# A change to a kernel

A Trainium2 kernel in Tile for eight cores. Each change is traced through the code before it is run; then its result is given, and at the end why.

## The inputs

From the reference program:

~~~python
kernel_name = 'mk_sandwich_d1_jaxref_r8_cef3d3'
~~~

The reference program's inputs, by name, type and shape, before any split over the cores:

~~~text
L0_attn_u: bfloat16 [16, 256, 128]
L0_attn_k: bfloat16 [128, 1024]
L0_attn_skip: bfloat16 [128]
L0_ffn_ew: bfloat16 [6, 3]
L0_ffn_act_w: bfloat16 [6]
L0_ffn_We: bfloat16 [20, 128, 128]
L0_ffn_be: bfloat16 [20, 128]
L0_ffn_Wq: bfloat16 [6, 128, 128]
L0_ffn_Wk: bfloat16 [6, 128, 128]
L0_ffn_Wv: bfloat16 [6, 128, 128]
L0_ffn_Wo: bfloat16 [6, 128, 128]
L0_ffn_ln_g: bfloat16 [128]
L0_ffn_ln_b: bfloat16 [128]
~~~

## The kernel

This version passes the check below.

~~~python
import numpy as np
from concourse import mybir
from concourse.masks import make_identity
F32 = mybir.dt.float32
BF = mybir.dt.bfloat16
F16 = mybir.dt.float16
AX = mybir.AxisListType
OP = mybir.AluOpType
AF = mybir.ActivationFunctionType
NL = 6
QSRC, KSRC, VSRC, EQ, EK, EV = [], [], [], [], [], []
_l = 0
for _c in range(NL):
    _n = min(_c + 1, 5)
    QSRC.append(_c - 1)
    KSRC.append(_c - _n)
    VSRC.append(_c - _n + _n // 2)
    EQ.append(_l + _n - 1)
    EK.append(_l)
    EV.append(_l + _n // 2)
    _l += _n
USED = sorted(set(EQ + EK + EV))
def input_shard_spec():
    return {"L0_attn_u": (("core_a", "core_b", "hbm"), None, None)}
def _tables():
    s = np.arange(128)[:, None].astype(np.float64)
    f = np.arange(128)[None, :].astype(np.float64)
    th = 2 * np.pi * (4 * f + 1) * s / 512.0
    fwd = np.concatenate([np.cos(th), np.sin(th)], axis=1)
    inv = np.concatenate([np.cos(th).T, np.sin(th).T], axis=1) / 128.0
    mask = np.zeros((128, 2))
    mask[(np.arange(128) // 16) % 2 == 0, 0] = 1.0
    mask[(np.arange(128) // 16) % 2 == 1, 1] = 1.0
    return (np.ascontiguousarray(fwd, dtype=np.float32), np.ascontiguousarray(inv, dtype=np.float32),
            np.ascontiguousarray(mask, dtype=np.float32))
def kernel(tc, ins, outs):
    nc = tc.nc
    out = outs[0]
    u, kin, skip = ins["L0_attn_u"], ins["L0_attn_k"], ins["L0_attn_skip"]
    V, S, G, PE = nc.vector, nc.scalar, nc.gpsimd, nc.tensor
    fwd_np, inv_np, mask_np = _tables()
    with (
        tc.sbuf_pool(name="const", bufs=1) as cp,
        tc.sbuf_pool(name="work", bufs=2) as wp,
        tc.psum_pool(name="ps", bufs=3) as pm,
        tc.psum_pool(name="pss", bufs=5) as pss,
    ):
        def ct(shape, dt, name):
            return cp.tile(shape, dt, name=name)
        def ps(dt=F32, n=512):
            return pm.tile([128, n], dt, name="m")
        ub = ct([128, 4, 128], BF, "ub")
        kb, skb = ct([128, 256], BF, "kb"), ct([128, 128], BF, "skb")
        fwd_d, inv_d, mask_d = (nc.inline_tensor(t, n) for t, n in ((fwd_np, "dft_fwd"), (inv_np, "dft_inv"), (mask_np, "head_mask")))
        fwd, inv = ct([128, 2, 128], F32, "fwd"), ct([128, 2, 128], F32, "inv")
        wqb, wkb, wvb, wob = (ct([128, NL, 128], BF, n) for n in ("wqb", "wkb", "wvb", "wob"))
        web = ct([128, 20, 128], BF, "web")
        sc_in = ct([128, 24], BF, "sc_in")
        mask = ct([128, 2], F32, "mask")
        beb = ct([20, 128], BF, "beb")
        gbc, bbc = ct([128, 128], BF, "gbc"), ct([128, 128], BF, "bbc")
        we = ins["L0_ffn_We"]
        nc.scalar.dma_start(out=kb[:], in_=kin[:, 0:256])
        nc.scalar.dma_start(out=skb[:], in_=skip[:].partition_broadcast(128))
        nc.sync.dma_start(out=ub[:], in_=u.rearrange("b (t p) d -> p (b t) d", p=128))
        nc.sync.dma_start(out=fwd[:], in_=fwd_d[:, :].rearrange("p (a b) -> p a b", a=2))
        nc.sync.dma_start(out=sc_in[:, 0:18], in_=ins["L0_ffn_ew"][:, :].rearrange("a b -> (a b)").partition_broadcast(128))
        nc.sync.dma_start(out=sc_in[:, 18:24], in_=ins["L0_ffn_act_w"][:].partition_broadcast(128))
        nc.sync.dma_start(out=inv[:], in_=inv_d[:, :].rearrange("p (a b) -> p a b", a=2))
        nc.sync.dma_start(out=web[:, 0:7, :], in_=we[0:7].rearrange("e d f -> d e f"))
        nc.sync.dma_start(out=wqb[:], in_=ins["L0_ffn_Wq"].rearrange("e d f -> d e f"))
        nc.sync.dma_start(out=wkb[:], in_=ins["L0_ffn_Wk"].rearrange("e d f -> d e f"))
        nc.sync.dma_start(out=wvb[:], in_=ins["L0_ffn_Wv"].rearrange("e d f -> d e f"))
        nc.sync.dma_start(out=beb[:], in_=ins["L0_ffn_be"][:, :])
        nc.sync.dma_start(out=mask[:], in_=mask_d[:, :])
        nc.sync.dma_start(out=web[:, 8:20, :], in_=we[8:20].rearrange("e d f -> d e f"))
        nc.sync.dma_start(out=wob[:], in_=ins["L0_ffn_Wo"].rearrange("e d f -> d e f"))
        nc.sync.dma_start(out=gbc[:], in_=ins["L0_ffn_ln_g"][:].partition_broadcast(128))
        nc.sync.dma_start(out=bbc[:], in_=ins["L0_ffn_ln_b"][:].partition_broadcast(128))
        ET = mybir.EngineType
        order = tc.manual_schedule(engines={ET.PE, ET.Activation, ET.DVE, ET.Pool})
        order.__enter__()
        nc.scalar.preload_act_table_set("natural_log_exp_and_others")
        id32, idb, idh = ct([128, 128], F32, "id32"), ct([128, 128], BF, "idb"), ct([128, 128], F16, "idh")
        warm = ct([128, 512], BF, "warm")
        V.memset(warm[:], 0.0)
        make_identity(nc, id32[:])
        eps = ct([128, 2], F32, "eps")
        V.memset(eps[:, 0:1], 1e-5)
        V.memset(eps[:, 1:2], 1e-6)
        vh = []
        for i in range(4):
            h = ct([128, 2, 8, 17], F16, f"vh{i}")
            V.memset(h[:, :, :, 16:17], 1.0)
            vh.append(h)
        def sps():
            return pss.tile([128, 2, 256], F32, name="s")
        def warm_up(n):
            x = sps()
            for _ in range(n):
                PE.matmul(x[:], lhsT=warm[:, 0:128], rhs=warm[:], start=True, stop=True)
        warm_up(6)
        V.tensor_copy(idb[:], id32[:])
        V.tensor_copy(idh[:], id32[:])
        def stats(srcs):
            n = len(srcs)
            st = wp.tile([128, n, 6], F32, name="ln_st", bufs=4)
            mv = wp.tile([128, n, 2], F32, name="ln_mv", bufs=4)
            for i, s in enumerate(srcs):
                V.bn_stats(st[:, i, :], s)
            for i in range(n):
                V.bn_aggr(mv[:, i, :], st[:, i, :])
            return mv
        def rstd_start(mv, i_eps, n):
            l = wp.tile([128, n], F32, name="rs_l", bufs=4)
            r = wp.tile([128, n], F32, name="rs_r", bufs=4)
            S.activation(l[:], mv[:, :, 1], AF.Ln, bias=eps[:, i_eps:i_eps + 1])
            S.activation(r[:], l[:], AF.Exp, scale=-0.5)
            return r
        def newton(mv, r, i_eps, n, split=False):
            v = wp.tile([128, n], F32, name="rs_v")
            a = wp.tile([128, n], F32, name="rs_a")
            r2 = wp.tile([128, n], F32, name="rs_r2")
            V.tensor_scalar(v[:], mv[:, :, 1], 1e-6 if i_eps else 1e-5, -0.5, OP.add, OP.mult)
            yield
            V.tensor_tensor(a[:], r[:], r[:], OP.mult)
            if split:
                yield
            V.tensor_tensor(a[:], a[:], v[:], OP.mult)
            if split:
                yield
            V.scalar_tensor_tensor(r2[:], a[:], 1.5, r[:], OP.add, OP.mult)
            return r2
        kT = ct([128, 2, 128], F32, "kT")
        p = ps(BF, 1024)
        for t in range(2):
            PE.transpose(p[:, t * 128:(t + 1) * 128], kb[:, t * 128:(t + 1) * 128], idb[:])
        xn = ct([128, 2, 2, 128], F32, "xn")
        def first_norm(b):
            mv = stats([ub[:, 2 * b + t, :] for t in range(2)])
            yield
            r = rstd_start(mv, 0, 2)
            yield
            r = yield from newton(mv, r, 0, 2, split=b == 1)
            if b == 0:
                for t in range(2):
                    V.tensor_scalar(xn[:, b, t, :], ub[:, 2 * b + t, :], mv[:, t, 0:1], r[:, t:t + 1], OP.subtract, OP.mult)
            else:
                yield
                nmr = wp.tile([128, 2], F32, name="nmr")
                V.scalar_tensor_tensor(nmr[:], mv[:, :, 0], -1.0, r[:], OP.mult, OP.mult)
                for t in range(2):
                    S.activation(xn[:, b, t, :], ub[:, 2 * b + t, :], AF.Identity, scale=r[:, t:t + 1], bias=nmr[:, t:t + 1])
        def steps(g, n):
            for _ in range(n):
                next(g, None)
        first = [first_norm(0), first_norm(1)]
        steps(first[0], 2)
        warm_up(2)
        V.tensor_copy(kT[:].rearrange("p t d -> p (t d)"), p[:, 0:256])
        steps(first[0], 9)
        steps(first[1], 1)
        kc, ks = sps(), sps()
        PE.matmul(ks[:, 0, :], lhsT=fwd[:, 1, :], rhs=kT[:], start=True, stop=True)
        PE.matmul(kc[:, 0, :], lhsT=fwd[:, 0, :], rhs=kT[:], start=True, stop=True)
        kf = ct([128, 5, 128], F32, "kfilt")
        S.copy(kf[:, 1, :], ks[:, 0, 0:128])
        V.tensor_tensor(kf[:, 0, :], kc[:, 0, 0:128], skb[:], OP.add)
        steps(first[1], 1)
        V.tensor_tensor(kf[:, 2, :], kc[:, 0, 128:256], kf[:, 1, :], OP.add)
        V.tensor_tensor(kf[:, 4, :], ks[:, 0, 128:256], kf[:, 0, :], OP.subtract)
        steps(first[1], 2)
        V.tensor_scalar(kf[:, 3, :], kf[:, 4, :], -1.0, None, OP.mult)
        steps(first[1], 1)
        sc = ct([128, 24], F32, "sc")
        G.tensor_copy(sc[:], sc_in[:])
        ew = sc[:, 0:18].rearrange("p (c j) -> p c j", j=3)
        sq, so = ct([128, NL], F32, "sq"), ct([128, NL], F32, "so")
        G.tensor_tensor(sq[:], ew[:, :, 0], ew[:, :, 1], OP.mult)
        G.tensor_scalar(sq[:], sq[:], 0.25, None, OP.mult)
        G.tensor_tensor(so[:], ew[:, :, 2], sc[:, 18:24], OP.mult)
        weT = ct([128, len(USED), 128], BF, "weT")
        wix = {e: i for i, e in enumerate(USED)}
        Aq, Akv = ct([128, NL, 128], F32, "Aq"), ct([128, NL, 2, 128], F32, "Akv")
        Ak, Av = Akv[:, :, 0, :], Akv[:, :, 1, :]
        Bn, Wo = ct([128, NL, 128], F32, "Bn"), ct([128, NL, 128], F32, "Wo")
        def we_transpose(i0, n):
            p = ps(BF, 1024)
            for j, e in enumerate(USED[i0:i0 + n]):
                PE.transpose(p[:, j * 128:(j + 1) * 128], web[:, e, :], idb[:])
            return lambda: S.copy(weT[:, i0:i0 + n, :].rearrange("p a b -> p (a b)"), p[:, 0:128 * n])
        def composite(c):
            p = ps()
            for j, (e, w) in enumerate(((EQ[c], wqb), (EK[c], wkb), (EV[c], wvb))):
                PE.matmul(p[:, j * 128:(j + 1) * 128], lhsT=weT[:, wix[e], :], rhs=w[:, c, :], start=True, stop=True)
            def evac():
                S.copy(Akv[:, c, :, :].rearrange("p a b -> p (a b)"), p[:, 128:384])
                S.activation(Aq[:, c, :], p[:, 0:128], AF.Identity, scale=sq[:, c:c + 1])
            return evac
        def bn_weight(c):
            G.tensor_scalar(Bn[:, c, :], web[:, EQ[c], :], ew[:, c, 0:1], None, OP.mult)
        def wo_weight(c):
            G.tensor_scalar(Wo[:, c, :], wob[:, c, :], so[:, c:c + 1], None, OP.mult)
        x0 = ct([128, 2, 2, 128], F32, "x0")
        X = []
        def forward(b):
            x = (sps(), sps())
            for i in range(2):
                PE.matmul(x[i][:, 0, :], lhsT=fwd[:, i, :], rhs=xn[:, b, :, :], start=True, stop=True)
                S.copy(x0[:, b, i, :], x[i][:, 0, 0:128])
            X.append([v[:, 0, :].rearrange("p (t d) -> p t d", t=2) for v in x])
            for i, x, f in ((0, 0, 2), (2, 0, 4), (1, 1, 3), (3, 1, 2)):
                G.tensor_tensor(qx[i][:, b, :], x0[:, b, x, :], kf[:, f, :], OP.mult)
        def product(b, i, x, f):
            V.tensor_tensor(pr[i][:, b, :, :], X[b][x], kf[:, f, :].unsqueeze(1).to_broadcast([128, 2, 128]), OP.mult)
        def combine(E, b, i):
            d, op = ((pa, OP.subtract), (pb, OP.add))[i]
            E.tensor_tensor(d[:, b, :, :], pr[2 * i][:, b, :, :], pr[2 * i + 1][:, b, :, :], op)
        yp = {}
        def inverse_1(b):
            if b == 0:
                yp[b, 1], yp[b, 0] = sps()[:, 0, 0:128], ps()[:, 0:128]
            else:
                x = sps()
                yp[b, 1], yp[b, 0] = x[:, 0, 0:128], x[:, 0, 128:256]
            for n, (i, x) in enumerate(((0, 0), (1, 2), (0, 1), (1, 3))):
                PE.matmul(yp[b, 1], lhsT=inv[:, i, :], rhs=qx[x][:, b, :], start=n == 0, stop=False)
        def inverse_2(b):
            for t in (1, 0):
                for i, x in ((0, pa), (1, pb)):
                    PE.matmul(yp[b, t], lhsT=inv[:, i, :], rhs=x[:, b, t, :], start=t == 0 and i == 0, stop=i == 1)
        pr = [ct([128, 2, 2, 128], F32, f"pr{i}") for i in range(4)]
        qx = [ct([128, 2, 128], F32, f"qx{i}") for i in range(4)]
        pa, pb = ct([128, 2, 2, 128], F32, "pa"), ct([128, 2, 2, 128], F32, "pb")
        PROD = ((0, 0, 0), (2, 0, 1), (1, 1, 1), (3, 1, 0))
        forward(0)
        product(0, *PROD[0])
        steps(first[1], 1)
        product(0, *PROD[1])
        steps(first[1], 9)
        for q in PROD[2:]:
            product(0, *q)
        inverse_1(0)
        combine(V, 0, 0)
        combine(V, 0, 1)
        forward(1)
        inverse_2(0)
        for q in PROD[0:3]:
            product(1, *q)
        combine(V, 1, 0)
        bq, bv, bn = ct([128, NL], F32, "bq"), ct([128, NL], F32, "bv"), ct([128, NL], F32, "bn")
        be0, beT = ct([128, NL], F32, "be0"), ct([128, 20], BF, "beT")
        x1, nn = ct([128, 4, 128], F32, "x1"), ct([128, 4, 128], F32, "nn")
        nT = {c: ct([128, 4, 128], F32, f"nT{c + 1}") for c in range(-1, NL)}
        def residual(b):
            mv = stats([yp[b, 1], yp[b, 0]])
            r = rstd_start(mv, 0, 2)
            yield
            yc = wp.tile([128, 2, 128], F32, name="yc")
            for t in range(2):
                V.tensor_scalar(yc[:, t, :], yp[b, t], mv[:, 1 - t, 0:1], None, OP.subtract)
            r = yield from newton(mv, r, 0, 2)
            for t in range(2):
                V.scalar_tensor_tensor(x1[:, 2 * b + t, :], yc[:, t, :], r[:, 1 - t:2 - t], ub[:, 2 * b + t, :], OP.mult, OP.add)
            yield
            mv = stats([x1[:, 2 * b + t, :] for t in range(2)])
            r = rstd_start(mv, 0, 2)
            yield
            r = yield from newton(mv, r, 0, 2)
            for t in range(2):
                V.tensor_scalar(nn[:, 2 * b + t, :], x1[:, 2 * b + t, :], mv[:, t, 0:1], r[:, t:t + 1], OP.subtract, OP.mult)
            yield
            p = ps()
            for t in range(2):
                PE.transpose(p[:, t * 128:(t + 1) * 128], nn[:, 2 * b + t, :], id32[:])
            yield
            S.copy(nT[-1][:, 2 * b:2 * b + 2, :], p[:, 0:256].rearrange("p (d t) -> p t d", t=2))
        kms, vls, cur, state = {}, {}, {}, {}
        def key_proj(c, b, p):
            PE.matmul(p[:, 0:256], lhsT=Ak[:, c, :], rhs=nT[KSRC[c]][:, 2 * b:2 * b + 2, :], start=True, stop=True)
            state["k", c, b] = p
        def key_evac(c, b):
            kf = wp.tile([128, 256], F32, name="kf")
            S.copy(kf[:], state["k", c, b][:, 0:256])
            if (c, b) == (0, 0):
                kms[c, b] = kf
                return
            m = wp.tile([128, 2, 256], F32, name="km", bufs=4)
            for e in range(2):
                G.tensor_scalar(m[:, e, :], kf[:], mask[:, e:e + 1], None, OP.mult)
            kms[c, b] = m
        def query_mask(t):
            qm = wp.tile([128, 2, 128], F32, name="qm")
            for e in range(2):
                V.tensor_scalar(qm[:, e, :], state[t]["q"][:], mask[:, e:e + 1], None, OP.mult)
            state[t]["qm"] = qm
        def val_proj(c, b, p):
            for kt in range(2):
                PE.matmul(p[:, kt * 128:(kt + 1) * 128], lhsT=nT[VSRC[c]][:, 2 * b + kt, :], rhs=Av[:, c, :], start=True, stop=True)
            state["v", c, b] = p
        def val_evac(c, b):
            vf_ = wp.tile([128, 256], F32, name="vf_")
            S.copy(vf_[:], state["v", c, b][:, 0:256])
            v4 = vf_[:].rearrange("p (s h d) -> p s h d", s=2, h=8)
            hi = vh[(2 * c + b) % 4]
            lo = wp.tile([128, 2, 8, 16], F16, name="vl", bufs=4)
            for kt in range(2):
                G.tensor_copy(hi[:, kt, :, 0:16], v4[:, kt, :, :])
                G.tensor_tensor(lo[:, kt, :, :], v4[:, kt, :, :], hi[:, kt, :, 0:16], OP.subtract)
            vls[c, b] = (hi, lo)
        def query(t, p):
            c, s = divmod(t, 4)
            PE.matmul(p[:, 256:384], lhsT=Aq[:, c, :], rhs=nT[c - 1][:, s, :], start=True, stop=True)
            state[t] = {"qp": p}
        def query_evac(t):
            qT = wp.tile([128, 128], F32, name="qT", bufs=3)
            S.activation(qT[:], state[t]["qp"][:, 256:384], AF.Identity, bias=bq[:, t // 4:t // 4 + 1])
            state[t]["q"] = qT
        def scores(t):
            c, s = divmod(t, 4)
            st, m = state[t], kms[c, s // 2]
            st["s"] = []
            for i in range(4):
                r = slice(32 * i, 32 * i + 32)
                x = pss.tile([128, 2, 256], F32, name="s")
                if t < 2:
                    for e in range(2):
                        PE.matmul(x[:, e, :], lhsT=st["qm"][r, e, :], rhs=m[r, :], start=True, stop=True)
                else:
                    PE.matmul(x[:], lhsT=st["q"][r, :], rhs=m[r, :, :], start=True, stop=True)
                st["s"].append(x)
            st["mx"] = wp.tile([128, 4, 2], F32, name="mx", bufs=4)
            st["p"] = wp.tile([128, 8, 256], F16, name="pt", bufs=3)
            st["pT"] = wp.tile([128, 16, 128], F16, name="pT", bufs=3)
        def rowmax(t, i):
            st = state[t]
            V.tensor_reduce(st["mx"][:, i, :], st["s"][i][:], AX.X, OP.max, negate=True)
        def expo(t, i):
            st = state[t]
            for e in range(2):
                S.activation(st["p"][:, 2 * i + e, :], st["s"][i][:, e, :], AF.Exp, bias=st["mx"][:, i, e:e + 1])
        def ptr(t, g):
            st = state[t]
            p = ps(F16, 1024)
            for j in range(8):
                h, kt = 4 * g + j // 2, j % 2
                PE.transpose(p[:, j * 128:(j + 1) * 128], st["p"][:, h, kt * 128:(kt + 1) * 128], idh[:])
            st["tp", g] = p
        def pevac(t, g, a=0, n=8):
            st = state[t]
            V.tensor_copy(st["pT"][:, 8 * g + a:8 * g + a + n, :].rearrange("p a b -> p (a b)"), st["tp", g][:, 128 * a:128 * (a + n)])
        def attnv(t, g):
            c, s = divmod(t, 4)
            st = state[t]
            hi, lo = vls[c, s // 2]
            if g == 0:
                st["av"] = ps()
            av = st["av"][:, 0:136].rearrange("p (h d) -> p h d", h=8)
            for h in range(4 * g, 4 * g + 4):
                for kt in range(2):
                    w = st["pT"][:, 2 * h + kt, :]
                    PE.matmul(av[:, h, :], lhsT=w, rhs=hi[:, kt, h, :], start=kt == 0, stop=False, skip_group_check=True)
                    PE.matmul(av[:, h, 0:16], lhsT=w, rhs=lo[:, kt, h, :], start=False, stop=kt == 1, skip_group_check=True)
        def norm(t):
            st = state[t]
            av = st["av"][:, 0:136].rearrange("p (h d) -> p h d", h=8)
            rs = wp.tile([128, 8, 1], F32, name="rs")
            V.reciprocal(rs[:], av[:, :, 16:17])
            cx = wp.tile([128, 8, 16], F32, name="cx")
            V.tensor_tensor(cx[:], av[:, :, 0:16], rs[:].to_broadcast([128, 8, 16]), OP.mult)
            st["cx"] = cx
        def ctxt(t):
            st = state[t]
            p = ps()
            PE.transpose(p[:, 0:128], st["cx"][:].rearrange("p h d -> p (h d)"), id32[:])
            st["cp"] = p
        def ctx_tile(t):
            state[t]["cT"] = wp.tile([128, 128], F32, name="cT")
            return state[t]["cT"]
        def ctxt_evac(t):
            cT = ctx_tile(t)
            S.copy(cT[:], state[t]["cp"][:, 0:128])
        def node(t):
            c, s = divmod(t, 4)
            p = ps()
            cT = state[t]["cT"]
            if c < NL - 1:
                PE.matmul(p[:, 0:128], lhsT=Bn[:, c, :], rhs=nT[c - 1][:, s, :], start=True, stop=False)
                PE.matmul(p[:, 0:128], lhsT=Wo[:, c, :], rhs=cT[:], start=False, stop=True)
            else:
                PE.matmul(p[:, 0:128], lhsT=bn_rep[:], rhs=id32[:], start=True, stop=False)
                PE.matmul(p[:, 0:128], lhsT=nT[c - 1][:, s, :], rhs=Bn[:, c, :], start=False, stop=False)
                PE.matmul(p[:, 0:128], lhsT=cT[:], rhs=Wo[:, c, :], start=False, stop=True)
            state[t]["np"] = p
        def node_evac(t):
            c, s = divmod(t, 4)
            if c < NL - 1:
                S.activation(nT[c][:, s, :], state[t]["np"][:, 0:128], AF.Identity, bias=bn[:, c:c + 1])
            elif s < 3:
                S.copy(nT[c][:, s, :], state[t]["np"][:, 0:128])
        NT = 4 * NL
        fins = [ct([128, 128], BF, f"fin{i}") for i in range(4)]
        every = [ct([128, 8, 2, 128], BF, f"every{i}") for i in range(2)]
        def tail(s):
            src = nT[NL - 1][:, s, :] if s < 3 else state[NT - 1]["np"][:, 0:128]
            a = wp.tile([128, 128], F32, name="fa", bufs=4)
            mv = stats([src])
            yield
            r = rstd_start(mv, 1, 1)
            if s < 1:
                G.tensor_scalar(a[:], src, mv[:, 0, 0:1], r[:], OP.subtract, OP.mult)
                G.tensor_tensor(a[:], a[:], gbc[:], OP.mult)
                G.tensor_tensor(a[:], a[:], bbc[:], OP.add)
            else:
                V.scalar_tensor_tensor(a[:], src, mv[:, 0, 0:1], gbc[:], OP.subtract, OP.mult)
                yield
                V.scalar_tensor_tensor(a[:], a[:], r[:], bbc[:], OP.mult, OP.add)
            yield
            mv = stats([a[:]])
            yield
            r = rstd_start(mv, 0, 1)
            if s < 1:
                G.tensor_scalar(a[:], a[:], mv[:, 0, 0:1], r[:], OP.subtract, OP.mult)
                G.tensor_tensor(fins[s][:], a[:], x1p[:, s, :], OP.add)
            else:
                V.tensor_scalar(a[:], a[:], mv[:, 0, 0:1], None, OP.subtract)
                yield
                V.scalar_tensor_tensor(fins[s][:], a[:], r[:], x1p[:, s, :], OP.mult, OP.add)
        tails = [tail(s) for s in range(4)]
        x1p = ct([128, 4, 128], F32, "x1p")
        def x1_rows(b):
            p = ps() if b else sps()[:, 0, :]
            for q in range(2):
                for t in range(2):
                    PE.matmul(p[64 * t:64 * t + 64, 128 * q:128 * q + 128], lhsT=id32[:, q::2], rhs=x1[:, 2 * b + t, :],
                              start=True, stop=True)
            return lambda: S.copy(x1p[:, 2 * b:2 * b + 2, :].rearrange("p t d -> p (t d)"), p[:, 0:256])
        bat = [residual(0), residual(1)]
        we_evac = we_transpose(0, 7)
        steps(bat[0], 1)
        we_evac()
        product(1, *PROD[3])
        combine(G, 1, 1)
        we_evac = we_transpose(7, len(USED) - 7)
        pbe = ps(BF, 1024)
        PE.transpose(pbe[:, 0:20], beb[:], idb[0:20, 0:20])
        S.copy(beT[:], pbe[:, 0:20])
        we_evac()
        steps(bat[0], 1)
        inverse_1(1)
        inverse_2(1)
        for c in range(NL):
            wo_weight(c)
        evac0 = composite(0)
        steps(bat[0], 1)
        evac1 = composite(1)
        steps(bat[0], 2)
        evac0()
        evac1()
        xrow = x1_rows(0)
        warm_up(3)
        steps(bat[0], 9)
        evac2 = composite(2)
        evac2()
        steps(bat[1], 1)
        for c in range(NL):
            V.tensor_scalar(be0[:, c:c + 1], beT[:, EQ[c]:EQ[c] + 1], ew[:, c, 0:1], None, OP.mult)
        pbias = ps()
        for c in range(NL):
            PE.matmul(pbias[:, c:c + 1], lhsT=wqb[:, c, :], rhs=beT[:, EQ[c]:EQ[c] + 1], start=True, stop=True)
            PE.matmul(pbias[:, 8 + c:9 + c], lhsT=wvb[:, c, :], rhs=beT[:, EV[c]:EV[c] + 1], start=True, stop=True)
        V.tensor_tensor(bq[:], pbias[:, 0:NL], sq[:], OP.mult)
        V.tensor_copy(bv[:], pbias[:, 8:8 + NL])
        steps(bat[1], 1)
        p0 = ps()
        query(0, p0)
        query_evac(0)
        p1 = ps()
        key_proj(0, 0, p1)
        key_evac(0, 0)
        query_mask(0)
        steps(bat[1], 1)
        p2 = ps()
        val_proj(0, 0, p2)
        query(1, p2)
        scores(0)
        evac3 = composite(3)
        query_evac(1)
        val_evac(0, 0)
        steps(bat[1], 2)
        evac3()
        query_mask(1)
        evac4 = composite(4)
        evac4()
        for c in range(NL):
            bn_weight(c)
        pbn = ps()
        for c in range(NL):
            PE.matmul(pbn[:, c:c + 1], lhsT=Wo[:, c, :], rhs=bv[:, c:c + 1], start=True, stop=True)
        xrow1 = x1_rows(1)
        for i in range(3):
            rowmax(0, i)
            expo(0, i)
        V.tensor_tensor(bn[:], pbn[:, 0:NL], be0[:], OP.add)
        bn_rep = ct([128, 128], F32, "bn_rep")
        G.tensor_copy(bn_rep[:], bn[:, NL - 1:NL].to_broadcast([128, 128]))
        steps(bat[1], 2)
        rowmax(0, 3)
        expo(0, 3)
        ptr(0, 0)
        pevac(0, 0)
        steps(bat[1], 9)
        xrow()
        xrow1()
        todo = []
        for t in range(NT - 1):
            prev = t > 0
            scores(t + 1)
            rowmax(t + 1, 0)
            if t == 0:
                p0 = ps()
                key_proj(0, 1, p0)
                key_evac(0, 1)
                composite(5)()
            for f in todo:
                f()
            todo = []
            if t == NT - 2:
                steps(tails[0], 1)
            if t + 2 < NT:
                p = ps()
                query(t + 2, p)
                if prev:
                    ctxt(t - 1)
                    ctxt_evac(t - 1)
                query_evac(t + 2)
            elif prev:
                ctxt(t - 1)
                ctxt_evac(t - 1)
            ptr(t, 1)
            rowmax(t + 1, 1)
            expo(t + 1, 0)
            expo(t + 1, 1)
            pevac(t, 1)
            if prev:
                node(t - 1)
            rowmax(t + 1, 2)
            if prev:
                node_evac(t - 1)
            rowmax(t + 1, 3)
            if t % 2 == 0 and t // 2 + 2 < 2 * NL:
                cb = divmod(t // 2 + 2, 2)
                key_proj(*cb, ps())
                todo.append(lambda cb=cb: key_evac(*cb))
            elif t % 2 == 1 and (t + 1) // 2 < 2 * NL - 1 or t == NT - 4:
                cb = divmod((t + 2) // 2, 2) if t == NT - 4 else divmod((t + 1) // 2, 2)
                val_proj(*cb, ps())
                todo.append(lambda cb=cb: val_evac(*cb))
            attnv(t, 0)
            attnv(t, 1)
            norm(t)
            if t == NT - 3:
                steps(tails[0], 1)
            expo(t + 1, 2)
            ptr(t + 1, 0)
            pevac(t + 1, 0)
            expo(t + 1, 3)
        t = NT - 1
        steps(tails[0], 1)
        steps(tails[1], 1)
        ctxt(t - 1)
        ctxt_evac(t - 1)
        ptr(t, 1)
        steps(tails[0], 9)
        node(t - 1)
        attnv(t, 0)
        pevac(t, 1)
        steps(tails[1], 2)
        node_evac(t - 1)
        attnv(t, 1)
        steps(tails[1], 1)
        warm_up(2)
        norm(t)
        steps(tails[2], 1)
        steps(tails[1], 1)
        ctxt(t)
        ctxt_evac(t)
        steps(tails[2], 1)
        steps(tails[1], 9)
        steps(tails[2], 1)
        node(t)
        steps(tails[3], 1)
        steps(tails[2], 1)
        steps(tails[3], 2)
        steps(tails[2], 1)
        steps(tails[3], 1)
        steps(tails[2], 9)
        steps(tails[3], 9)
        order.__exit__(None, None, None)
        ov = out.rearrange("(r b) (p q) d -> p r b (q d)", r=8, q=2)
        with tc.collective(replica_groups=[list(range(8))], shared_outs=[e[:] for e in every], sems=2) as cc:
            incs = [0, 0]
            for i in range(4):
                b, q = divmod(i, 2)
                incs[b] += cc.remote_dma_broadcast_einops(every[b][:, :, q, :], fins[i][:],
                                                          remote_sem=cc.sems[b], repeat="R p f -> S p R f")
            for b in range(2):
                cc.wait_inc(cc.sems[b], incs[b], acquire=[every[b][:]])
        for b in range(2):
            nc.sync.dma_start(out=ov[:, :, b, :], in_=every[b][:].rearrange("p r q d -> p r (q d)"))
~~~

## The check

Each version is built for the chip and then run in the instruction-level simulator with its race detector on. The run must end, and the outputs must be finite and agree with the reference within bounds. A version can fail by a data race, a semaphore race, a deadlock, NaN or inf, wrong values, a read of memory that it has not written, or a refusal by the build. The simulator fills memory that was never written with NaN and refuses most reads of bytes that still belong to an earlier tile. Tile gives a tile its slot at its first write; tiles of one tag take their slots in the order in which the code first writes them, while other ready work may be reordered; a deadlock over slots is found when the kernel is built.

## Change 1, to the kernel above

~~~diff
--- before.py
+++ after.py
@@ -90,8 +90,8 @@
         V.memset(eps[:, 1:2], 1e-6)
         vh = []
         for i in range(4):
-            h = ct([128, 2, 8, 17], F16, f"vh{i}")
-            V.memset(h[:, :, :, 16:17], 1.0)
+            h = ct([128, 2, 8, 33], F16, f"vh{i}")
+            V.memset(h[:, :, :, 32:33], 1.0)
             vh.append(h)
         def sps():
             return pss.tile([128, 2, 256], F32, name="s")
@@ -276,12 +276,13 @@
             yield
             S.copy(nT[-1][:, 2 * b:2 * b + 2, :], p[:, 0:256].rearrange("p (d t) -> p t d", t=2))
         kms, vls, cur, state = {}, {}, {}, {}
-        def key_proj(c, b, p):
-            PE.matmul(p[:, 0:256], lhsT=Ak[:, c, :], rhs=nT[KSRC[c]][:, 2 * b:2 * b + 2, :], start=True, stop=True)
+        def key_proj(c, b, p, o=0):
+            p = p[:, o:o + 256]
+            PE.matmul(p, lhsT=Ak[:, c, :], rhs=nT[KSRC[c]][:, 2 * b:2 * b + 2, :], start=True, stop=True)
             state["k", c, b] = p
         def key_evac(c, b):
             kf = wp.tile([128, 256], F32, name="kf")
-            S.copy(kf[:], state["k", c, b][:, 0:256])
+            S.copy(kf[:], state["k", c, b])
             if (c, b) == (0, 0):
                 kms[c, b] = kf
                 return
@@ -294,27 +295,30 @@
             for e in range(2):
                 V.tensor_scalar(qm[:, e, :], state[t]["q"][:], mask[:, e:e + 1], None, OP.mult)
             state[t]["qm"] = qm
-        def val_proj(c, b, p):
+        def val_proj(c, b, p, o=0):
+            p = p[:, o:o + 256]
             for kt in range(2):
                 PE.matmul(p[:, kt * 128:(kt + 1) * 128], lhsT=nT[VSRC[c]][:, 2 * b + kt, :], rhs=Av[:, c, :], start=True, stop=True)
             state["v", c, b] = p
         def val_evac(c, b):
             vf_ = wp.tile([128, 256], F32, name="vf_")
-            S.copy(vf_[:], state["v", c, b][:, 0:256])
+            S.copy(vf_[:], state["v", c, b])
             v4 = vf_[:].rearrange("p (s h d) -> p s h d", s=2, h=8)
             hi = vh[(2 * c + b) % 4]
-            lo = wp.tile([128, 2, 8, 16], F16, name="vl", bufs=4)
             for kt in range(2):
                 G.tensor_copy(hi[:, kt, :, 0:16], v4[:, kt, :, :])
-                G.tensor_tensor(lo[:, kt, :, :], v4[:, kt, :, :], hi[:, kt, :, 0:16], OP.subtract)
-            vls[c, b] = (hi, lo)
+                G.tensor_tensor(hi[:, kt, :, 16:32], v4[:, kt, :, :], hi[:, kt, :, 0:16], OP.subtract)
+            vls[c, b] = hi
         def query(t, p):
             c, s = divmod(t, 4)
             PE.matmul(p[:, 256:384], lhsT=Aq[:, c, :], rhs=nT[c - 1][:, s, :], start=True, stop=True)
             state[t] = {"qp": p}
         def query_evac(t):
             qT = wp.tile([128, 128], F32, name="qT", bufs=3)
-            S.activation(qT[:], state[t]["qp"][:, 256:384], AF.Identity, bias=bq[:, t // 4:t // 4 + 1])
+            if t < 2:
+                S.activation(qT[:], state[t]["qp"][:, 256:384], AF.Identity, bias=bq[:, t // 4:t // 4 + 1])
+            else:
+                V.tensor_scalar(qT[:], state[t]["qp"][:, 256:384], bq[:, t // 4:t // 4 + 1], None, OP.add)
             state[t]["q"] = qT
         def scores(t):
             c, s = divmod(t, 4)
@@ -352,26 +356,27 @@
         def attnv(t, g):
             c, s = divmod(t, 4)
             st = state[t]
-            hi, lo = vls[c, s // 2]
+            v = vls[c, s // 2]
             if g == 0:
                 st["av"] = ps()
-            av = st["av"][:, 0:136].rearrange("p (h d) -> p h d", h=8)
+            av = st["av"][:, 0:264].rearrange("p (h d) -> p h d", h=8)
             for h in range(4 * g, 4 * g + 4):
                 for kt in range(2):
-                    w = st["pT"][:, 2 * h + kt, :]
-                    PE.matmul(av[:, h, :], lhsT=w, rhs=hi[:, kt, h, :], start=kt == 0, stop=False, skip_group_check=True)
-                    PE.matmul(av[:, h, 0:16], lhsT=w, rhs=lo[:, kt, h, :], start=False, stop=kt == 1, skip_group_check=True)
+                    PE.matmul(av[:, h, :], lhsT=st["pT"][:, 2 * h + kt, :], rhs=v[:, kt, h, :], start=kt == 0, stop=kt == 1,
+                              skip_group_check=True)
         def norm(t):
             st = state[t]
-            av = st["av"][:, 0:136].rearrange("p (h d) -> p h d", h=8)
+            E = V if t == NT - 1 else G
+            av = wp.tile([128, 8, 33], F32, name="av")
+            V.tensor_copy(av[:].rearrange("p h d -> p (h d)"), st["av"][:, 0:264])
             rs = wp.tile([128, 8, 1], F32, name="rs")
-            V.reciprocal(rs[:], av[:, :, 16:17])
+            V.reciprocal(rs[:], av[:, :, 32:33])
             cx = wp.tile([128, 8, 16], F32, name="cx")
-            V.tensor_tensor(cx[:], av[:, :, 0:16], rs[:].to_broadcast([128, 8, 16]), OP.mult)
+            E.tensor_tensor(cx[:], av[:, :, 0:16], av[:, :, 16:32], OP.add)
+            E.tensor_tensor(cx[:], cx[:], rs[:].to_broadcast([128, 8, 16]), OP.mult)
             st["cx"] = cx
-        def ctxt(t):
+        def ctxt(t, p):
             st = state[t]
-            p = ps()
             PE.transpose(p[:, 0:128], st["cx"][:].rearrange("p h d -> p (h d)"), id32[:])
             st["cp"] = p
         def ctx_tile(t):
@@ -380,9 +385,8 @@
         def ctxt_evac(t):
             cT = ctx_tile(t)
             S.copy(cT[:], state[t]["cp"][:, 0:128])
-        def node(t):
+        def node(t, p):
             c, s = divmod(t, 4)
-            p = ps()
             cT = state[t]["cT"]
             if c < NL - 1:
                 PE.matmul(p[:, 0:128], lhsT=Bn[:, c, :], rhs=nT[c - 1][:, s, :], start=True, stop=False)
@@ -527,52 +531,50 @@
             todo = []
             if t == NT - 2:
                 steps(tails[0], 1)
-            if t + 2 < NT:
-                p = ps()
-                query(t + 2, p)
-                if prev:
-                    ctxt(t - 1)
-                    ctxt_evac(t - 1)
-                query_evac(t + 2)
-            elif prev:
-                ctxt(t - 1)
+            ptr(t, 1)
+            expo(t + 1, 0)
+            if prev:
+                ctxt(t - 1, ps())
                 ctxt_evac(t - 1)
-            ptr(t, 1)
             rowmax(t + 1, 1)
-            expo(t + 1, 0)
             expo(t + 1, 1)
             pevac(t, 1)
-            if prev:
-                node(t - 1)
             rowmax(t + 1, 2)
-            if prev:
-                node_evac(t - 1)
-            rowmax(t + 1, 3)
+            p = ps()
+            if t + 2 < NT:
+                query(t + 2, p)
             if t % 2 == 0 and t // 2 + 2 < 2 * NL:
                 cb = divmod(t // 2 + 2, 2)
-                key_proj(*cb, ps())
+                key_proj(*cb, p)
                 todo.append(lambda cb=cb: key_evac(*cb))
             elif t % 2 == 1 and (t + 1) // 2 < 2 * NL - 1 or t == NT - 4:
                 cb = divmod((t + 2) // 2, 2) if t == NT - 4 else divmod((t + 1) // 2, 2)
-                val_proj(*cb, ps())
+                val_proj(*cb, p)
                 todo.append(lambda cb=cb: val_evac(*cb))
+            if prev:
+                node(t - 1, p[:, 384:512])
+            if t + 2 < NT:
+                query_evac(t + 2)
+            rowmax(t + 1, 3)
+            expo(t + 1, 2)
+            if prev:
+                node_evac(t - 1)
+            expo(t + 1, 3)
             attnv(t, 0)
             attnv(t, 1)
+            ptr(t + 1, 0)
             norm(t)
             if t == NT - 3:
                 steps(tails[0], 1)
-            expo(t + 1, 2)
-            ptr(t + 1, 0)
             pevac(t + 1, 0)
-            expo(t + 1, 3)
         t = NT - 1
         steps(tails[0], 1)
         steps(tails[1], 1)
-        ctxt(t - 1)
+        ctxt(t - 1, ps())
         ctxt_evac(t - 1)
         ptr(t, 1)
         steps(tails[0], 9)
-        node(t - 1)
+        node(t - 1, ps())
         attnv(t, 0)
         pevac(t, 1)
         steps(tails[1], 2)
@@ -583,12 +585,12 @@
         norm(t)
         steps(tails[2], 1)
         steps(tails[1], 1)
-        ctxt(t)
+        ctxt(t, ps())
         ctxt_evac(t)
         steps(tails[2], 1)
         steps(tails[1], 9)
         steps(tails[2], 1)
-        node(t)
+        node(t, ps())
         steps(tails[3], 1)
         steps(tails[2], 1)
         steps(tails[3], 2)
~~~

### Trace

1. The diff, hunk by hunk.
 - `vh{i}` grows from 17 to 33 columns per head, and the ones column moves from 16 to 32.
 - `key_proj` and `val_proj` take an offset `o=0` and keep the slice `p[:, o:o + 256]`. The evacuations read that slice.
 - `val_evac` drops the tag `vl`. The low part goes to `hi[:, kt, :, 16:32]`, and `vls` holds one tile.
 - `query_evac` uses VectorE for t >= 2.
 - `attnv` issues one 33-column matmul per (h, kt) into `st["av"][:, 0:264]`.
 - `norm` copies PSUM to a new work tile `av`, then adds and multiplies on GpSimd (VectorE at t = 23).
 - `ctxt` and `node` receive their PSUM tile. In the loop, query, key or value, and node share one bank.
 - The loop order of `ptr`, `expo`, `query`, `node` and the evacuations changes. The calls after the loop pass `ps()`.

2. The 33 columns: who writes them before the first read? `V.memset(h[:, :, :, 32:33], 1.0)` fills column 32. `G.tensor_copy(hi[:, kt, :, 0:16], ...)` fills 0..15 and the subtract fills 16..31, for both kt and all 8 heads. `rhs=v[:, kt, h, :]` therefore reads only written bytes. The subtract reads columns 0:16 and writes 16:32, so it does not overlap itself. Heads start at 66-byte steps, a multiple of 2 as fp16 requires.

3. Are the values refreshed in time? `val_evac(0, 0)` runs before the loop. t=1 projects (0,1), evacuated at the head of t=2, before `attnv(2)`. t=3 projects (1,0), evacuated at t=4. t=19 gives (5,0). t=20 passes `t == NT - 4` and gives divmod(11, 2) = (5,1), evacuated at t=21, before `attnv(22)`. Buffer reuse: (2,0) has index 4, so it reuses `vh[0]` at t=8, after the reads by t=0 and 1. Tile tracks that hazard on the tile.

4. Accumulation in `attnv`. The output is 264 fp32 = 1056 bytes, inside one 2 KiB bank. Could each head's `start` destroy an earlier head? The Trainium skill's PSUM page says `first_mm` clears bits over the bank, not data. Head h runs kt=0 with start and kt=1 adding before head h+1 starts, so no sum is open across a clear. The two `attnv` halves keep that order, since matmuls complete in program order.

5. `norm`. GpSimd cannot touch PSUM. The GpSimd operands are `av`, `cx` and `rs`, all from `wp`; only `V.tensor_copy(av..., st["av"][:, 0:264])` reads PSUM. Inside `norm` the local `av` is the work tile, so the name does not leak a PSUM operand. The result is (hi + lo) / sum, with the sum at column 32: the same quantity as before. The in-place multiply keeps element order. `cx` has two slots, and `cx(t)` is read by `ctxt(t)` at trip t+1, before `cx(t+2)` is written.

6. The shared bank `p`. Columns are key or value 0:256, query 256:384, node 384:512, all disjoint. Does a later `start` break an earlier group? On TensorE, `query` starts and stops, then `key_proj` or both value matmuls start and stop, then `node` starts and adds with one or two more matmuls. No group is open when another starts. `node` slices `p[:, 0:128]` of a 128-column view, giving 384:512; `node_evac` reads the same view.

7. Engines on that bank: VectorE `query_evac`, ScalarE `node_evac` and a later ScalarE `key_evac` all touch it, and TensorE `node` writes while query data waits there. Could a bank collision occur? These are slices of one tile, and Tile serialises any two engines on one bank of a tensor. `query_evac` is written after `node`, so it waits for it; `node_evac` follows in turn. It closes as ordered accesses.

8. Slots of tag `m` (3). A middle trip first writes: ptr(t,1), ctxt(t-1), p, av(t), ptr(t+1,0).
 - ptr(t+1,0) needs the ctxt slot: `ctxt_evac` is earlier.
 - The next ptr(t+1,1) can take p's slot: `query_evac` and `node_evac` ran in trip t, and key or value evacuation is in `todo`, run before `ptr(t, 1)` of that trip.
 - Next ctxt can take av(t)'s slot, read only by the copy in `norm(t)`, earlier.
 - Next p can take ptr(t+1,0)'s slot, freed by `pevac(t + 1, 0)`, earlier.
 - av(t+1) needs ptr(t+1,1), freed by `pevac` in the same trip, earlier.
 Every wait points backward in the written order, so the manual order on four engines cannot close a cycle.

9. First trip, t=0: key_proj(0,1) and composite(5) are evacuated at once. ptr(0,1), p with query(2) and key (1,0), av, ptr(1,0): the fourth needs ptr(0,1), freed by `pevac(0,1)`. Last trip, t=22: no query and no projection, so p's only writer is node(21), which is also its only read. After the loop: ctxt(22) takes p, ptr(23,1) takes av(22), node(22) takes ptr(23,0), av(23) takes ctxt(22). Then ctxt(23) needs ptr(23,1), freed by `pevac(t, 1)`, and node(23) needs node(22), freed by `node_evac(t - 1)`. All are earlier.

10. Is node data late for a query? `query(t + 2)` reads layer c-1 row s, which is node t-2, evacuated in trip t-1. `val_proj(1,0)` at t=3 reads nT[0] rows 0 and 1, evacuated in trips 1 and 2. `val_proj(1,1)` at t=5 reads nodes 2 and 3, evacuated in trips 3 and 4. KSRC values are -1 or, for c=5, 0: old data. tails[0] first steps at t=21 after `node_evac(20)` in the same trip; tails[1] steps after the loop, after `node_evac(21)`.

11. Softmax order. `expo(t+1,0)` follows `rowmax(t+1,0)`; `expo(t+1,1)` follows rowmax 1; `expo` 2 and 3 follow their rowmaxes. `ptr(t+1,0)` reads heads 0..3, from expo 0 and 1. `ptr(t,1)` reads heads 4..7, from expo 2 and 3 of the previous trip. Tag `s` (5 slots): all four expos of t+1 precede `scores(t+2)`, so slots return in time.

12. `query_evac` on VectorE: one PSUM tensor input and `bq` as a per-partition fp32 scalar, out to SBUF; legal. `qT` has three slots; qT(t+2) displaces qT(t-1), whose scores ended two trips before. t=0 and 1 keep ScalarE, and `query_mask` follows them. SBUF grows by 2048 for `vh`, 2112 for `av`, less 2048 for `vl`: about 2 KiB, small.

13. Weighing: no fault found. The riskiest new access is `node(t - 1, p[:, 384:512])`, in a bank still holding unread query and key data. It closes because start clears bits and not data, no group is open there, and `for f in todo` evacuates before `ptr(t, 1)` claims a slot. The forecast is a pass; what remains open is any builder rule that the printed lines do not show.

Verdict before the run: it passes the check (chance of passing: 93 in 100).

### Result

The version passed the check.

## Why change 1 passed

A near version read memory that it had not written, or went out of bounds:

~~~text
concourse.bass_interp.WorkerFailure: Worker process crashed during simulation: 1 (exit code 1), 2 (exit code 1), 3 (exit code 1), 4 (exit code 1), 5 (exit code 1), 6 (exit code 1), 7 (exit code 1), 8 (exit code 1)
Worker 1 raised RuntimeError: Attempt to read data for sbuf tensor mx_600 (id: 128) accessed memory that's uninitialized
(The other workers' errors are in this exception's `raised`, and on stderr.)
~~~

From that version to this one:

~~~diff
--- before.py
+++ after.py
@@ -537,6 +537,6 @@
                 ctxt(t - 1, ps())
                 ctxt_evac(t - 1)
+            rowmax(t + 1, 1)
             expo(t + 1, 1)
-            rowmax(t + 1, 1)
             pevac(t, 1)
             rowmax(t + 1, 2)
~~~

One place where the reordered loop can break is the softmax chain. `expo` takes its bias from `st["mx"][:, i, e:e + 1]`, and only `rowmax(t, i)` writes that row. The new order packs `rowmax`, `expo`, `ctxt` and the evacuations together, so one misplaced pair breaks it.

The line that keeps it right is `rowmax(t + 1, 1)`, placed before `expo(t + 1, 1)`. The other three pairs keep the same order: `rowmax(t + 1, 0)` precedes `expo(t + 1, 0)`, and indices 2 and 3 follow suit. Each `expo` therefore has an earlier writer of its own two columns for Tile to wait on.

The near version differed only in having `expo(t + 1, 1)` first. `rowmax(t + 1, 0)` had already written row 0, so the tile had its slot, but row 1 had no earlier writer and no dependency could be made to a later one. Its run stopped with a read of `mx_600` that was `uninitialized`. The message does not name the instruction, but only `expo` reads `mx`, and only `expo(t + 1, 1)` stood before the writer of its row, so that `expo` is the reader, likely in the first trip.

The deciding rule comes from the code and the message: a read is ordered only behind writes that the code issues before it. How the near version would behave on a chip is not run.

The trace in hindsight. The forecast was right. Step 11 decided it: "`expo(t+1,1)` follows rowmax 1" is exactly the order that the near version lacked. One clause is false, without effect on the forecast: step 9 says that `node(21)` is also the only read of `p` in the last trip, but `node(21)` only writes it and `node_evac(21)` reads it. The other steps hold. Recounted, the value projections of trips 1, 3, 19 and 20, the slot sequence of tag `m`, and the 2048, 2112 and 2048 bytes all hold. Step 13 named the shared bank with `node(t - 1, p[:, 384:512])` as the riskiest access; it is sound, but the near version's fault lay in the softmax order that step 11 closed. The result settles, for the build and the simulator, the doubt left in step 13 about unseen builder rules. It settles nothing about a chip.

To carry over. When a software-pipelined loop is reordered, match each indexed read such as `expo(t + 1, i)` with the call that writes that same index, and confirm that the writer comes first in the code. A write to another row of the same tile does not cover it.
